# A change to a kernel

A Trainium2 kernel in Tile. Each change is traced through the code before it is run; then its result is given, and at the end why.

## The inputs

From the reference program:

~~~python
kernel_name = 'mk_adj_preln_d4_adj_128_3893f7'
~~~

The reference program's inputs, by name, type and shape:

~~~text
x: float32 [2708, 128]
adj: float32 [2708, 2708]
L1_gnn_msg_w: float32 [128, 256]
L1_gnn_msg_b: float32 [128]
L1_gnn_upd_w: float32 [128, 256]
L1_gnn_upd_b: float32 [128]
L1_gnn_ln_w: float32 [128]
L1_gnn_ln_b: float32 [128]
L2_gnn_W_msg: float32 [128, 128]
L2_gnn_b_msg: float32 [128]
L2_gnn_W_ih: float32 [384, 128]
L2_gnn_W_hh: float32 [384, 128]
L2_gnn_b_ih: float32 [384]
L2_gnn_b_hh: float32 [384]
L3_gnn_ff0_w: float32 [2, 128, 128]
L3_gnn_ff1_w: float32 [2, 128, 128]
L3_gnn_attn_w: float32 [2, 256]
L3_gnn_g1: float32 [128]
L3_gnn_b1: float32 [128]
L3_gnn_g2: float32 [128]
L3_gnn_b2: float32 [128]
~~~

## The kernel

This version passes the check below. Parts that the changes do not touch are left out, as marked.

~~~python
from contextlib import ExitStack
import concourse.bass as bass
import concourse.tile as tile
from concourse import mybir
from concourse._compat import with_exitstack
from concourse.masks import make_identity
F32 = mybir.dt.float32
BF16 = mybir.dt.bfloat16
AF = mybir.ActivationFunctionType
ALU = mybir.AluOpType
AX = mybir.AxisListType
U16 = mybir.dt.uint16
I32 = mybir.dt.int32
U8 = mybir.dt.uint8
PSUM = bass.MemoryType.PSUM
P = 128
N = 2708
D = 128
NT = (N + P - 1) // P
FULL = N // P
TAIL = N - FULL * P
CH = 512
CHUNKS = [(c, min(CH, N - c)) for c in range(0, N, CH)]
# ... lines 24 to 28 left out
NB = (N + JB - 1) // JB
S = 8
E = P
GROUPS = [(t, min(4, NT - t)) for t in range(0, NT, 4)]
# ... lines 33 to 38 left out
def listed_layers(ctx: ExitStack, tc: tile.TileContext, x, adj, w, out, flag):
    nc = tc.nc
    const = ctx.enter_context(tc.tile_pool(name="const", bufs=1))
    small = ctx.enter_context(tc.tile_pool(name="small", bufs=3))
    dram = ctx.enter_context(tc.tile_pool(name="dram", bufs=1, space=bass.MemoryType.DRAM))
    wdram = ctx.enter_context(tc.tile_pool(name="wdram", bufs=2, space=bass.MemoryType.DRAM))
    ps = ctx.enter_context(tc.tile_pool(name="ps", bufs=2, space=PSUM))
    def bank(name):
        return ps.tile([P, CH], F32, tag="ps", name=name)
    xs = const.tile([P, NT, D], F32, name="xs")
    h = const.tile([P, NT, D], F32, name="hs")
    adjT = dram.tile([P, NT, N], F32, name="adjT")
    nc.vector.memset(xs[:, NT - 1, :], 0.0)
    nc.sync.dma_start(xs[:, 0:4, :], x[0 : 4 * P, :].rearrange("(t p) d -> p t d", p=P))
    def load_rest():
        for t, k in GROUPS[1:-1]:
# ... lines 55 to 57 left out
    ident = const.tile([P, P], F32, name="ident")
    make_identity(nc, ident)
# ... lines 60 to 63 left out
    def load_columns(pool, name):
        k = w[name].shape[0] // P
        t = pool.tile([P, k], F32, name=name)
        nc.sync.dma_start(t, w[name].rearrange("(k p) -> p k", p=P), allow_slow_non_contiguous=True)
        return t
    def load_rows(pool, name):
        t = pool.tile([P, w[name].shape[0]], F32, name=name)
        nc.sync.dma_start(t, w[name].partition_broadcast(P))
        return t
# ... lines 73 to 93 left out
    def scale_rows(dst, src, rstd, shift, func):
        for q in range(len(src)):
            nc.scalar.activation(dst[q], src[q], func, bias=shift[:, q : q + 1], scale=rstd[:, q : q + 1])
# ... lines 97 to 101 left out
    def span(t, k):
        return t * P, min(k * P, N - t * P)
    def turn(dst, p, rows, k, first=0, copy=None):
        for q in range(k):
            m = size(first + q)
            nc.tensor.transpose(p[:, q * P : q * P + m], rows(q)[0:m, :], ident[0:m, 0:m])
        n = span(first, k)[1]
        (copy or nc.vector.tensor_copy)(dst, p[:, 0:n])
# ... lines 110 to 112 left out
    keep = lists.enter_context(tc.tile_pool(name="keep", bufs=1))
    val = keep.tile([P, NT, NB, S], F32, name="val")
    col = keep.tile([P, NT, NB, S], U16, name="col")
    own = keep.tile([P, NT], F32, name="own")
# ... lines 117 to 127 left out
    nc.gpsimd.tensor_copy(ident_h, ident)
    part = keep.tile([P, 1], F32, name="part")
    nc.gpsimd.iota(part, [[0, 1]], base=0, channel_multiplier=1, allow_small_or_imprecise_dtypes=True)
    before = keep.tile([P, P], BF16, name="before")
# ... lines 132 to 139 left out
    for q in range(2):
        nc.gpsimd.tensor_copy(xb[q][:, :, 4 * S : 4 * S + R], part.unsqueeze(1).to_broadcast([P, NB, R]))
# ... lines 142 to 147 left out
    hT = sumT
    with tc.tile_pool(name="l0c", bufs=1) as fix:
        offdiag = fix.tile([P, P], F32, name="offdiag")
        nc.vector.tensor_scalar(offdiag, ident, -1.0, 1.0, ALU.mult, ALU.add)
        sums = fix.tile([P, NT, len(GROUPS)], F32, name="sums")
        nc.gpsimd.memset(sums, 1.0)
        RT = NT - 4
        flat = fix.tile([P, 4, RT], F32, name="flat")
        shifts, ve, rstd, tmp = (flat[:, q, :] for q in range(4))
# ... lines 157 to 161 left out
        def sum_squares(pool):
            for t in range(4, NT):
                junk = pool.tile([P, D], F32, name="junk")
                nc.scalar.activation(
                    junk, xs[:, t, :], AF.Square, bias=shifts[:, t - 4 : t - 3], accum_out=ve[:, t - 4 : t - 3]
# ... lines 167 to 174 left out
        def normal_rows(g):
            t, k = GROUPS[g]
            scale_rows(tiles_of(h, t, k), tiles_of(xs, t, k), rstd[:, t - 4 :], shifts[:, t - 4 :], AF.Relu)
        with (
            tc.tile_pool(name="l0", bufs=2) as rows,
            tc.tile_pool(name="l0k", bufs=2) as pool,
            tc.tile_pool(name="l0t", bufs=8) as turned,
            tc.tile_pool(name="l0p", bufs=1, space=PSUM) as acc,
        ):
            accs = [acc.tile([P, CH], F32, name=f"acc{c}") for c in range(len(CHUNKS))]
# ... lines 185 to 192 left out
            def list_row_tile(n):
# ... lines 194 to 205 left out
                nc.gpsimd.tensor_tensor(marks[n][:, 0:m], a[:, d0 : d0 + m], ident[:, 0:m], ALU.mult)
# ... lines 207 to 219 left out
            def sign_sums(n):
# ... lines 221 to 223 left out
                dg = marks.pop(n)[:, 0:m]
                nc.scalar.activation(dg, dg, AF.Copy, accum_out=own[:, n : n + 1])
# ... lines 226 to 232 left out
            def turn_blocks(gi, j):
                g0, gk = GROUPS[gi]
                i0, iw = span(g0, gk)
                k = size(j)
                p = bank("p_T")
                for q in range(gk):
                    m = size(g0 + q)
                    nc.tensor.transpose(
                        p[0:k, q * P : q * P + m], sets[gi][0:m, q, j * P : j * P + k], ident[0:m, 0:m]
                    )
                aT = turned.tile([P, CH], F32, name="aT")
                nc.scalar.activation(aT[0:k, 0:iw], p[0:k, 0:iw], AF.Copy, accum_out=sums[0:k, j, gi : gi + 1])
                nc.sync.dma_start(adjT[0:k, j, i0 : i0 + iw], aT[0:k, 0:iw])
            with tc.manual_schedule():
# ... lines 247 to 250 left out
                for gi, (g0, gk) in enumerate(GROUPS):
# ... lines 252 to 262 left out
                    for j in range(NT):
                        turn_blocks(gi, j)
                        now = len(steps) * (j + 1) // NT if gk == 4 else min(len(steps), j + 1)
                        for step in steps[done:now]:
                            if not ahead:
                                aggregate_rows(*step)
                        done = now
# ... lines 270 to 276 left out
                        if j == NT - 2 and gi + 1 < len(GROUPS):
# ... lines 278 to 281 left out
                for ci, (c, cw) in enumerate(CHUNKS):
                    copy = nc.vector.tensor_copy if ci % 2 == 0 else nc.scalar.copy
                    copy(sumT[:, c : c + cw], accs[ci][:, 0:cw])
        deg = fix.tile([P, 3, NT], F32, name="deg")
        dsum, lim, fin = (deg[:, q, :] for q in range(3))
        nc.vector.reduce_sum(dsum, sums, AX.X)
        nc.vector.reciprocal(inv, dsum)
        nc.vector.tensor_scalar(lim, inv, FMAX, -FMAX, ALU.min, ALU.max)
        nc.vector.tensor_tensor(fin, lim, inv, ALU.is_equal)
        nc.vector.tensor_tensor(inv, lim, fin, ALU.mult)
    W_msgT, W_ihT, W_hhT = load(late, "W_msgT"), load(late, "W_ihT"), load(late, "W_hhT")
    b_msg, b_ih, b_hh = load_columns(late, "b_msg"), load_columns(late, "b_ih"), load_columns(late, "b_hh")
    ff0T, ff0, ff1T = load(late, "ff0T"), load(late, "ff0"), load(late, "ff1T")
    attn = load_columns(late, "attn")
    gain1, shift1, gain2, shift2 = (load_columns(late, v) for v in ("g1", "b1", "g2", "b2"))
    gate_b = late.tile([P, 2], F32, name="gate_b")
    half_b = late.tile([P, 1], F32, name="half_b")
    NX = 2 * D + 4
    w_x = late.tile([P, NX], F32, name="w_x")
    def late_weights():
        nc.vector.tensor_tensor(gate_b, b_ih[:, 0:2], b_hh[:, 0:2], ALU.add)
        nc.vector.tensor_scalar(gate_b, gate_b, 0.5, None, ALU.mult)
        nc.vector.tensor_scalar(half_b, b_hh[:, 2:3], 0.5, None, ALU.mult)
        nc.vector.tensor_copy(w_x[:, 0 : 2 * D], ff0T)
        for k in range(2):
            p = bank("p_w")[:, 0:2]
            nc.tensor.matmul(p, ff0[:, k, :], attn[:, 2 * k : 2 * k + 2], start=True, stop=True)
            nc.vector.tensor_copy(w_x[:, 2 * D + k : 2 * D + k + 1], p[:, 1:2])
            nc.vector.tensor_copy(w_x[:, 2 * D + 2 + k : 2 * D + 3 + k], p[:, 0:1])
    with (
        tc.tile_pool(name="l1c", bufs=1) as fix,
        tc.tile_pool(name="l1i", bufs=2) as work,
        tc.tile_pool(name="l1w", bufs=1) as once,
        tc.tile_pool(name="l1s", bufs=4) as selpool,
        tc.tile_pool(name="l1b", bufs=3) as three,
        tc.tile_pool(name="l1q", bufs=2) as putpool,
        tc.tile_pool(name="l1y", bufs=2, space=PSUM) as ypool,
        tc.tile_pool(name="l1m", bufs=2, space=PSUM) as mpool,
        tc.tile_pool(name="l1p", bufs=1, space=PSUM) as acc,
        tc.tile_pool(name="l1r", bufs=1, space=PSUM) as rpool,
    ):
# ... lines 323 to 331 stand in the diff
            nc.vector.tensor_tensor(rest, src, dst[0], ALU.subtract)
            nc.scalar.copy(dst[1], rest)
            nc.gpsimd.tensor_tensor(dst[2], rest, dst[1], ALU.subtract)
        state = {}
        def count_rows(t):
            some = work.tile([P, NB, S], BF16, name="some")
            nc.vector.tensor_scalar(some, val[:, t, :, :], 0.0, None, ALU.is_gt)
            with nc.allow_low_precision("counts up to 8"):
                nc.vector.reduce_sum(rows_n[:, t, :], some, AX.X)
        def compare(dst, numbers, op):
            nc.vector.tensor_tensor(
                dst.rearrange("p b (x r) -> p b x r", r=R),
                count_h.rearrange("p (x r) -> p x r", r=R).unsqueeze(1).to_broadcast([P, NB, P // R, R]),
                numbers.unsqueeze(2).to_broadcast([P, NB, P // R, R]),
                op,
            )
        def load_late(t):
            units = late_blocks[(t - 1) * AT_ONCE : t * AT_ONCE] if t > 0 else []
            if not units:
                return
            cols = work.tile([P, AT_ONCE, JB], F32, name="cols_a")
            state["late", t] = []
            for i, (n, b) in enumerate(units):
                m, k = size(n), width(b)
                nc.sync.dma_start(cols[0:m, i, 0:k], adj[n * P : n * P + m, b * JB : b * JB + k])
                state["late", t].append((n, b, cols[0:m, i, 0:k]))
        def list_late(t):
            units = state.pop(("late", t), [])
            for n, b, a in units:
                nc.vector.max(val[0 : size(n), n, b, :], a)
            for n, b, a in units:
                nc.vector.max_index(col[0 : size(n), n, b, :], val[0 : size(n), n, b, :], a)
        def rank(t):
            p = rpool.tile([P, CH], F32, tag="r", name="p_r")
            nc.tensor.matmul(p[:, 0:NB], before, rows_n[:, t, :], start=True, stop=True)
            nc.vector.tensor_copy(ends[:, t, :], p[:, 0:NB])
            nc.vector.tensor_copy(ends4, p[:, 0:NB].unsqueeze(2).to_broadcast([P, NB, R]))
        def describe(t):
            x = xb[t % 2]
            rest = once.tile([P, NB, S], F32, name="v_r")
            split([x[:, :, q * S : (q + 1) * S] for q in range(3)], val[:, t, :, :], rest)
# ... lines 373 to 383 left out
        def fetch(t, half):
# ... lines 385 to 391 left out
            nc.scalar.copy(
# ... lines 393 to 395 left out
        def place(t):
            st = state[t]
            lead = st["lead"]
            slot = work.tile([P, NB], F32, name="slot")
            nc.vector.tensor_scalar(slot, lead[:, :, R], part, -1.0, ALU.subtract, ALU.mult)
            hot = once.tile([P, NB, S], F32, name="hot")
            nc.vector.tensor_tensor(
                hot,
                count[:, 0:S].unsqueeze(1).to_broadcast([P, NB, S]),
                slot.unsqueeze(2).to_broadcast([P, NB, S]),
                ALU.is_equal,
            )
            picked = once.tile([P, NB, 4, S], F32, name="picked")
            for half, y in enumerate(st.pop("ys")):
                bs = slice(half * HB, (half + 1) * HB)
                nc.vector.tensor_tensor(
                    picked[:, bs, :, :],
                    y[:, :, 0 : 4 * S].rearrange("p b (q s) -> p b q s", s=S),
                    hot[:, bs, :].unsqueeze(2).to_broadcast([P, HB, 4, S]),
# ... lines 415 to 417 left out
            where = work.tile([P, NB], BF16, name="where")
            with nc.allow_low_precision("column numbers"):
                nc.vector.tensor_reduce(where, picked[:, :, 3, :], AX.X, ALU.max)
            nc.vector.reduce_sum(value, picked[:, :, 0:3, :], AX.XY)
            mine = work.tile([P, NB, P], BF16, name="mine")
            compare(mine, lead[:, :, 0:R], ALU.is_equal)
            st["value"], st["where"], st["mine"] = value, where, mine
        def put_values(t):
            st = state[t]
            for q, n in enumerate((HP, NB - HP)):
                st["put", q] = putpool.tile([P, n, P], F32, name=f"put{q}")
            for b in range(HP):
                nc.gpsimd.tensor_scalar(
                    st["put", 0][:, b, :], st["mine"][:, b, :], st["value"][:, b : b + 1], None, ALU.mult
                )
        def put_more(t, k):
            st = state[t]
            for b in range(HP + (NB - HP) * (k - 1) // (GB - 1), HP + (NB - HP) * k // (GB - 1)):
                nc.scalar.activation(
                    st["put", 1][:, b - HP, :], st["mine"][:, b, :], AF.Identity, scale=st["value"][:, b : b + 1]
                )
        def pass_on(t):
            st = state[t]
            p = rpool.tile([P, 2 * CH], BF16, tag="r", name="p_w")
            nc.tensor.transpose(p[0:NB, 0:E], st.pop("where"), ident_h)
            turned = work.tile([NB, E], BF16, name="where_T")
            nc.scalar.copy(turned, p[0:NB, 0:E])
            passed = wdram.tile([NB, E], BF16, name="passed")
            nc.sync.dma_start(passed, turned)
            st["spread"] = once.tile([P, NB, E], BF16, name="spread")
            nc.sync.dma_start(
                st["spread"].rearrange("p b e -> p (b e)"), passed.rearrange("b e -> (b e)").partition_broadcast(P)
            )
        def columns(t):
            st = state[t]
# ... lines 453 to 491 stand in the diff
            for b in range(b0, b0 + n):
                kb = width(b)
                for q in range(3):
                    nc.tensor.matmul(
                        p[:, b - b0, :], st["sel"][:, b, :], s3[:, q, t % 2, :], start=(q == 0), stop=False
                    )
                for q in range(3):
                    nc.tensor.matmul(
                        p[:, b - b0, :], st["cols"][0:kb, b, :], d3[0:kb, b, q, :], start=False, stop=(q == 2)
                    )
            st["p", k] = p
        def activate(t, k):
            n = min(4, NB - 4 * k)
            g = three.tile([P, 4, D], F32, name="g1")
            nc.scalar.activation(g[:, 0:n, :], state[t].pop(("p", k))[:, 0:n, :], AF.Gelu)
            state[t]["g", k] = g
        def gather(t, k):
            st = state[t]
            m = size(t)
            if k == 0 and t % 4 == 0:
                aggs[t // 4] = acc.tile([P, 4, P], F32, name="agg1")
            agg = aggs[t // 4][:, t % 4, 0:m]
# ... lines 514 to 526 stand in the diff
                aggs[g] = once.tile([D, 4, P], F32, name="aggT")
                if m < P:
                    nc.scalar.copy(aggs[g][:, 0 : k - 1, :], p[:, 0 : k - 1, :])
# ... lines 530 to 535 stand in the diff
            t, k = GROUPS[g]
            if step == 0:
                u = work.tile([P, 4, D], F32, name="u1")
                p = rpool.tile([P, CH], F32, tag="r", name="p_u")
                agg = aggs.pop(g)
                if size(t + k - 1) < P:
                    nc.vector.memset(u[:, k - 1, :], 0.0)
                for q in range(k):
                    m, c = size(t + q), (t + q) * P
                    pq = p[0:m, q * D : (q + 1) * D]
                    nc.tensor.matmul(pq, hT[:, c : c + m], upd_wT[:, 0, :], start=True, stop=False)
                    nc.tensor.matmul(pq, agg[:, q, 0:m], upd_wT[:, 1, :], start=False, stop=True)
                pv = p.rearrange("p (t d) -> p t d", t=4)
                bv = upd_b.unsqueeze(1).to_broadcast([P, 4, D])
                whole = k if size(t + k - 1) == P else k - 1
                nc.vector.tensor_tensor(u[:, 0:whole, :], pv[:, 0:whole, :], bv[:, 0:whole, :], ALU.add)
                if whole < k:
                    nc.vector.tensor_tensor(u[0:TAIL, whole, :], pv[0:TAIL, whole, :], upd_b[0:TAIL, :], ALU.add)
                ups[g] = [u]
            u = ups[g][0]
            rows = tiles_of(u, 0, k)
            if step == 1:
                nc.scalar.activation(u[:, 0:k, :], u[:, 0:k, :], AF.Gelu)
            if step == 2:
                nc.vector.tensor_tensor(u[:, 0:k, :], u[:, 0:k, :], h[:, t : t + k, :], ALU.add)
                ups[g].append(moments(rows, "n1u"))
            if step in (3, 6):
                ups[g].append(factors(*ups[g].pop()))
            if step == 4:
                scale_rows(rows, rows, *ups[g].pop(), AF.Identity)
                for v, op in ((ln_w, ALU.mult), (ln_b, ALU.add)):
                    nc.gpsimd.tensor_tensor(u[:, 0:k, :], u[:, 0:k, :], v.unsqueeze(1).to_broadcast([P, k, D]), op)
            if step == 5:
                nc.vector.tensor_tensor(xs[:, t : t + k, :], xs[:, t : t + k, :], u[:, 0:k, :], ALU.add)
                ups[g].append(moments(tiles_of(xs, t, k), "n2"))
            if step == 7:
                scale_rows(tiles_of(h, t, k), tiles_of(xs, t, k), *ups[g].pop(), AF.Relu)
                ups.pop(g)
        def updates(t):
            for g, (first, k) in enumerate(GROUPS):
                step = t - (first + k + 1)
                if 0 <= step < STEPS:
                    update(g, step)
        GB = (NB + 3) // 4
        def period(t, between=()):
            now, c, b, a = (0 <= t + q < NT for q in range(4))
            last = 0 <= t - 1 < NT
            if c and not between:
                put_values(t + 1)
            for k in range(GB):
                for step in between[k : k + 1]:
                    step()
                if now:
                    combine(t, k)
                    activate(t, k)
                if k < 2:
                    if last:
                        gather(t - 1, GB - 2 + k)
                    if k == 0 and c:
                        pass_on(t + 1)
                    if k == 1 and a:
                        rank(t + 3)
                    if k == 1 and last:
                        close_tile(t - 1)
                elif now:
                    gather(t, k - 2)
                if k in (1, 2) and b:
# ... lines 603 to 608 stand in the diff
                    if a:
                        select_rows(t + 3)
                    if now and t + 4 < NT:
                        count_rows(t + 4)
                    updates(t)
                if k > 0 and c:
                    put_more(t + 1, k)
                if k == 3 and c:
                    columns(t + 1)
                if k == 3 and b:
                    place(t + 2)
                if k == 4 and a:
                    finish_rows(t + 3)
                if k == 4:
                    load_late(t + 1)
                if k == GB - 1:
                    list_late(t)
        def spread_sums(g):
            t, k = GROUPS[g]
            p = mpool.tile([P, 4, D], F32, name="p_m")
            for q in range(k):
                m = size(t + q)
                nc.tensor.transpose(p[0:m, q, :], sumT[:, (t + q) * P : (t + q) * P + m], ident)
            state["p", g] = p
        def enter(g):
            t, k = GROUPS[g]
            p = state.pop(("p", g))
            for q in range(k):
                m = size(t + q)
                nc.vector.scalar_tensor_tensor(
                    xs[0:m, t + q, :], p[0:m, q, :], inv[0:m, t + q : t + q + 1], xs[0:m, t + q, :],
                    op0=ALU.mult, op1=ALU.add,
                )
            state["m", g] = moments(tiles_of(xs, t, k), "n1")
        def rows(g):
            t, k = GROUPS[g]
            scale_rows(tiles_of(h, t, k), tiles_of(xs, t, k), *factors(*state.pop(("m", g))), AF.Relu)
        def turn_rows(g):
            t, k = GROUPS[g]
            c, n = span(t, k)
            turn(hT[:, c : c + n], bank("p_h1"), lambda q: h[:, t + q, :], k, t, nc.scalar.copy)
        def blocks_of(g):
            return 4 * g, min(4, NB - 4 * g)
        def destinations(g):
            b0, bn = blocks_of(g)
            p = bank("p_d")
            pv = p.rearrange("p (b d) -> p b d", b=4)
            for b in range(b0, b0 + bn):
                k = width(b)
                nc.tensor.matmul(pv[0:k, b - b0, :], hT[:, b * JB : b * JB + k], msg_wT[:, 1, :], start=True, stop=True)
            whole = bn if width(b0 + bn - 1) == JB else bn - 1
            state["d", g] = [
                (pv[0:k, q0:q1, :], [d3[0:k, b0 + q0 : b0 + q1, q, :] for q in range(3)], q0, q1, k)
                for q0, q1, k in ((0, whole, JB), (whole, bn, width(NB - 1)))
                if q1 > q0
            ]
# ... lines 665 to 671 stand in the diff
                nc.scalar.copy(dst[1], r)
                nc.gpsimd.tensor_tensor(dst[2], r, dst[1], ALU.subtract)
        def fetch_both(t):
            for half in range(2):
                fetch(t, half)
        def put_rest(t):
            for k in range(1, GB):
                put_more(t, k)
        with tc.manual_schedule():
            for step, n in (
                (spread_sums, 0), (spread_sums, 1), (rank, 0), (enter, 0),
                (select_rows, 0), (describe, 0), (enter, 1), (spread_sums, 2), (rows, 0), (turn_rows, 0),
# ... lines 684 to 690 stand in the diff
                (split_destinations, 3), (put_values, 0), (destinations, 4), (put_rest, 0), (finish_rows, 2),
            ):
                step(n)
            def fourth():
                split_destinations(4)
                destinations(5)
            def fifth():
                split_destinations(5)
                put_values(1)
            period(0, (fourth, fifth))
            for t in range(1, NT + 1):
                period(t)
            for t in range(NT + 1, NT + 1 + STEPS):
                updates(t)
        lost = fix.tile([P, 3, NT], F32, name="lost1")
        nc.vector.reduce_sum(lost[:, 0, :], rows_n, AX.X)
        nc.vector.tensor_scalar(lost[:, 1, :], own, 0.0, None, ALU.is_gt)
        nc.vector.tensor_scalar(lost[:, 2, :], own, 0.0, None, ALU.is_lt)
        nc.vector.tensor_tensor(lost[:, 0, :], lost[:, 0, :], lost[:, 1, :], ALU.add)
        nc.vector.tensor_tensor(lost[:, 0, :], lost[:, 0, :], lost[:, 2, :], ALU.subtract)
        nc.vector.tensor_tensor(lost[:, 0, :], lost[:, 0, :], total, ALU.not_equal)
        nc.vector.reduce_sum(flag, lost[:, 0, :], AX.X)
        over = fix.tile([P, 2], F32, name="over1")
        many = once.tile([P, NT, NB], BF16, tag="picked", name="many")
        nc.vector.tensor_tensor(many, ends, rows_n, ALU.add)
        nc.vector.tensor_scalar(many, many, float(E), None, ALU.is_gt)
        nc.vector.reduce_sum(over[:, 0:1], many, AX.XY)
        nc.vector.tensor_scalar(many, val[:, :, :, S - 1], 0.0, None, ALU.is_gt)
        nc.vector.reduce_sum(over[:, 1:2], many, AX.XY)
        for q in range(2):
            nc.vector.tensor_tensor(flag, flag, over[:, q : q + 1], ALU.add)
    lists.close()
    l3 = ctx.enter_context(tc.tile_pool(name="l3", bufs=1))
    h3 = l3.tile([P, NT, D], F32, name="h3")
    mask = l3.tile([P, NT, N], U8, name="mask")
# ... lines 726 to 731 left out
    nc.vector.tensor_copy(ident_8, ident)
# ... lines 733 to 751 left out
    def weigh(run, unit, pool):
        c, n = span(*run)
# ... lines 754 to 761 left out
    def products(run, numbers, pool, ahead, before=None):
# ... lines 763 to 794 left out
    def banks_of(run, numbers):
        return [
            accs.tile([P, CH], F32, tag=f"acc{b}", name="att")[:, 0 : 3 * (D + 1)].rearrange("p (s d) -> p s d", s=3)
# ... lines 798 to 811 left out
    def evacuate(run, banks):
# ... lines 813 to 819 left out
        while s < 2 * rn:
# ... lines 821 to 826 left out
            copy = nc.vector.tensor_copy if s // 3 % 3 == 2 else nc.scalar.copy
            copy(res[0:m, s : s + k, :], banks[s // 3][0:m, s % 3 : s % 3 + k, :])
# ... lines 829 to 831 left out
    def close(run, sums, first):
        res, inv3, whole = sums
        k0 = min(2, run[1] - first)
        t0 = run[0] + first
        n = 2 * k0
        att = out_pool.tile([P, 4, D], F32, name="att_s")
        for s in range(n):
            i = s % 2 * run[1] + first + s // 2
# ... lines 840 to 849 left out
        scale_rows(rows, rows, *factors(*mv), AF.Identity)
        yield 4
        p = bank("p_aT")
        for s in range(n):
            nc.tensor.transpose(p[:, s * P : (s + 1) * P], att[:, s, :], ident)
        spend(0.25 * n)
        zT = out_pool.tile([P, 4, P], F32, name="z4T")
        nc.scalar.activation(
            zT[:, 0:n, :], p.rearrange("p (s i) -> p s i", s=4)[:, 0:n, :], AF.Identity, bias=shift2, scale=gain2
# ... lines 859 to 869 left out
        nc.scalar.activation(el, v, AF.Relu, scale=-1.0)
        nc.scalar.activation(po, v, AF.Relu, scale=0.5)
        nc.scalar.activation(el, el, AF.Exp, scale=-1.0)
# ... lines 873 to 885 left out
    def close_run(run, sums, apart=9):
        for first in range(0, run[1], 2):
            follow(close(run, sums, first))
            yield apart
    with (
        tc.tile_pool(name="l2a", bufs=3) as apool,
        tc.tile_pool(name="l2g", bufs=1) as pool,
        tc.tile_pool(name="l2z", bufs=2) as zpool,
        tc.tile_pool(name="l3v", bufs=4) as vpool,
        tc.manual_schedule(),
    ):
        def aggregate(t0, k0, pa, j0):
            c, n = span(t0, k0)
            jn = min(PIECE, NT - j0)
            a = apool.tile([P, PIECE, CH], F32, name="a2")
# ... lines 901 to 911 left out
            for j in range(j0, j0 + jn):
# ... lines 913 to 916 left out
                spend(n / CH)
                advance()
        def finish_chunk(t0, k0, pa):
            c, n = span(t0, k0)
            u = n / CH
            aggc = pool.tile([D, CH], F32, tag="t2", name="aggc")
            nc.scalar.copy(aggc[:, 0:n], pa[:, 0:n])
            hc = zpool.tile([D, CH], F32, name="hc")
            turn(hc[:, 0:n], bank("p_h2"), lambda q: h[:, t0 + q, :], k0, t0, nc.scalar.copy)
# ... lines 926 to 933 left out
            msg = pool.tile([D, CH], F32, name="msg")
            nc.scalar.activation(msg[:, 0:n], p[:, 0:n], AF.Relu, bias=b_msg[:, 0:1])
            prz = [accs.tile([P, CH], F32, tag=f"acc{2 + k}", name="p_rz") for k in range(2)]
            ph = accs.tile([P, CH], F32, tag="acc4", name="p_hn")
            pi = accs.tile([P, CH], F32, tag="acc5", name="p_in")
            nc.tensor.matmul(ph[:, 0:n], W_hhT[:, 2 * D : 3 * D], hc[:, 0:n], start=True, stop=True)
            half_n = pool.tile([D, CH], F32, tag="t1", name="half_n")
            nc.scalar.activation(half_n[:, 0:n], ph[:, 0:n], AF.Identity, bias=half_b, scale=0.5)
            for k in range(2):
                nc.tensor.matmul(prz[k][:, 0:n], W_hhT[:, k * D : (k + 1) * D], hc[:, 0:n], start=True, stop=False)
            gate = pool.tile([D, 2, CH], F32, name="gate")
            for k in range(2):
                nc.tensor.matmul(prz[k][:, 0:n], W_ihT[:, k * D : (k + 1) * D], msg[:, 0:n], start=False, stop=True)
                nc.scalar.activation(gate[:, k, 0:n], prz[k][:, 0:n], AF.Tanh, bias=gate_b[:, k : k + 1], scale=0.5)
            nc.tensor.matmul(pi[:, 0:n], W_ihT[:, 2 * D : 3 * D], msg[:, 0:n], start=True, stop=True)
            spend(7 * u)
            nn = pool.tile([D, CH], F32, tag="t2", name="nn")
# ... lines 951 to 954 left out
            nc.scalar.activation(nn[:, 0:n], nn[:, 0:n], AF.Tanh, bias=b_ih[:, 2:3])
            yield 2
            y = pool.tile([D, CH], F32, tag="t1", name="y2")
# ... lines 958 to 963 left out
            for q in range(k0):
                m = size(t0 + q)
                nc.tensor.transpose(p[0:m, q * D : (q + 1) * D], y[:, q * P : q * P + m], ident)
            spend(u)
            for q0, q1, m in ((0, whole, P), (whole, k0, TAIL)):
                if q1 > q0:
                    xv = xs[0:m, t0 + q0 : t0 + q1, :]
                    pv = p[0:m, q0 * D : q1 * D].rearrange("p (q d) -> p q d", d=D)
                    nc.vector.tensor_tensor(xv, xv, pv, ALU.add)
# ... lines 973 to 980 left out
            scale_rows(tiles_of(z, 0, k0), h_rows, *factors(*mv), AF.Identity)
            yield 4
            zT = zpool.tile([D, CH], F32, name="z3T")
            turn(
                zT[:, 0:n], bank("p_z"), lambda q: z[:, q, :], k0, t0,
                lambda dst, src: nc.scalar.activation(dst, src, AF.Identity, bias=shift1, scale=gain1),
# ... lines 987 to 989 left out
            for q in range(k0):
# ... lines 991 to 995 left out
                nc.scalar.activation(hv[0:m, t, :, D], p[0:m, 2 * D : 2 * D + 2], AF.Exp, scale=0.01)
                nc.scalar.activation(lift[0:m, t, :], p[0:m, 2 * D : 2 * D + 2], AF.Exp, scale=0.99)
                nc.scalar.copy(score[0:m, t, :], p[0:m, 2 * D : NX])
# ... lines 999 to 1005 left out
            nc.scalar.activation(
                own_e[:, 0 : 2 * k0].rearrange("p (k t) -> p k t", k=2),
                score[:, t0 : t0 + k0, 2:4].rearrange("p t k -> p k t"), AF.Exp, scale=-0.99,
# ... lines 1009 to 1011 left out
            nc.tensor.transpose(p[0 : 2 * k0, 0:P], own_e[:, 0 : 2 * k0], ident)
            turned = zpool.tile([8, P], F32, name="own_T")
            nc.scalar.copy(turned[0 : 2 * k0, :], p[0 : 2 * k0, 0:P])
            passed = wdram.tile([8, P], F32, name="own_d")
            nc.scalar.dma_start(passed[0 : 2 * k0, :], turned[0 : 2 * k0, :])
            yield 6
            for k in range(2):
                nc.scalar.dma_start(
                    row[:, k, c : c + n],
                    passed[k * k0 : (k + 1) * k0, :].rearrange("t i -> (t i)")[0:n].partition_broadcast(P),
                )
        for g, (t0, k0) in enumerate(GROUPS):
            pa = accs.tile([P, CH], F32, tag=f"acc{g % 2}", name="p_agg")
# ... lines 1025 to 1040 left out
    with tc.tile_pool(name="l3w", bufs=5) as wpool, tc.manual_schedule():
# ... lines 1042 to 1051 left out
def dense_layers(ctx: ExitStack, tc: tile.TileContext, x, adj, w, out):
    nc = tc.nc
    const = ctx.enter_context(tc.tile_pool(name="const", bufs=1))
    small = ctx.enter_context(tc.tile_pool(name="small", bufs=4))
    ps = ctx.enter_context(tc.tile_pool(name="ps", bufs=2, space=PSUM))
    def bank(name):
        return ps.tile([P, CH], F32, tag="ps", name=name)
# ... lines 1059 to 1065 left out
    ident = const.tile([P, P], F32, name="ident")
    make_identity(nc, ident)
    offdiag = const.tile([P, P], F32, name="offdiag")
    nc.vector.tensor_scalar(offdiag, ident, -1.0, 1.0, ALU.mult, ALU.add)
# ... lines 1070 to 1075 left out
    def load_columns(name):
        k = w[name].shape[0] // P
        t = const.tile([P, k], F32, name=name)
        nc.scalar.dma_start(t, w[name].rearrange("(k p) -> p k", p=P), allow_slow_non_contiguous=True)
        return t
    def load_rows(name):
        t = const.tile([P, w[name].shape[0]], F32, name=name)
        nc.scalar.dma_start(t, w[name].partition_broadcast(P))
        return t
    msg_wT, upd_wT = load_matrix("msg_wT"), load_matrix("upd_wT")
    W_msgT, W_ihT, W_hhT = load_matrix("W_msgT"), load_matrix("W_ihT"), load_matrix("W_hhT")
    ff0T, ff1T = load_matrix("ff0T"), load_matrix("ff1T")
    msg_b, b_msg = load_columns("msg_b"), load_columns("b_msg")
    b_ih, b_hh = load_columns("b_ih"), load_columns("b_hh")
    attn = load_columns("attn")
    upd_b, ln_w, ln_b = load_rows("upd_b"), load_rows("ln_w"), load_rows("ln_b")
    g1, b1, g2, b2 = load_rows("g1"), load_rows("b1"), load_rows("g2"), load_rows("b2")
    def over_groups(v, groups):
        return v.unsqueeze(1).to_broadcast([P, groups, D])
    def layer_norm(dst, src, groups, relu=False, gain=None, shift=None):
        with tc.tile_pool(name="ln", bufs=1) as pool:
# ... lines 1097 to 1102 left out
            nc.vector.tensor_tensor(xc, src, mean.unsqueeze(2).to_broadcast([P, groups, D]), ALU.add)
# ... lines 1104 to 1112 left out
            scale = rstd.unsqueeze(2).to_broadcast([P, groups, D])
            if relu:
                nc.vector.scalar_tensor_tensor(dst, xc, 0.0, scale, op0=ALU.max, op1=ALU.mult)
            elif gain is None:
                nc.vector.tensor_tensor(dst, xc, scale, ALU.mult)
            else:
                nc.vector.tensor_tensor(xc, xc, scale, ALU.mult)
                nc.vector.tensor_tensor(xc, xc, over_groups(gain, groups), ALU.mult)
                nc.vector.tensor_tensor(dst, xc, over_groups(shift, groups), ALU.add)
    def rows_to_T(dst, rows):
        for t0 in range(0, NT, 4):
            p = bank("p_rT")
            ts_ = range(t0, min(t0 + 4, NT))
            for k, t in enumerate(ts_):
                nc.tensor.transpose(p[:, k * P : k * P + size(t)], rows[0 : size(t), t, :], ident[0 : size(t), 0 : size(t)])
            c = min(4 * P, N - t0 * P)
            nc.vector.tensor_copy(dst[:, t0 * P : t0 * P + c], p[:, 0:c])
    def block_T(dst, src, n, evacuate):
        for t0 in range(0, NT, 4):
            p = bank("p_bT")
            ts_ = list(range(t0, min(t0 + 4, NT)))
            for k, t in enumerate(ts_):
                nc.tensor.transpose(p[0 : size(t), k * P : k * P + n], src[0:n, t * P : t * P + size(t)], ident[0:n, 0:n])
            pv = p.rearrange("p (k n) -> p k n", n=P)
            whole = sum(size(t) == P for t in ts_)
            evacuate(dst[:, t0 : t0 + whole, 0:n], pv[:, 0:whole, 0:n])
            if whole < len(ts_):
                evacuate(dst[0:TAIL, FULL, 0:n], pv[0:TAIL, whole, 0:n])
    layer_norm(h, xs, NT, relu=True)
    with tc.tile_pool(name="l0", bufs=3) as pool, tc.tile_pool(name="l0p", bufs=6, space=PSUM) as acc:
        G = 3
        for e0 in range(0, NT, G):
# ... lines 1145 to 1153 left out
            accs = [acc.tile([P, D + 1], F32, tag="acc", name="acc0") for _ in es]
# ... lines 1155 to 1174 left out
    layer_norm(h, xs, NT, relu=True)
    with tc.tile_pool(name="l1", bufs=1) as keep:
        hT = keep.tile([D, N], F32, name="hT1")
        sT = keep.tile([D, N], F32, name="sT")
        dT = keep.tile([D, N], F32, name="dT")
        agg = keep.tile([D, 2, N], F32, name="agg1")
        rows_to_T(hT, h)
        for c, n in CHUNKS:
            p = bank("p_s")
            nc.tensor.matmul(p[:, 0:n], msg_wT[:, 0, :], hT[:, c : c + n], start=True, stop=True)
            nc.scalar.activation(sT[:, c : c + n], p[:, 0:n], AF.Identity, bias=msg_b[:, 0:1])
            p = bank("p_d")
            nc.tensor.matmul(p[:, 0:n], msg_wT[:, 1, :], hT[:, c : c + n], start=True, stop=True)
            nc.vector.tensor_copy(dT[:, c : c + n], p[:, 0:n])
        with (
            tc.tile_pool(name="l1a", bufs=1) as apool,
            tc.tile_pool(name="l1s", bufs=2) as spool,
            tc.tile_pool(name="l1r", bufs=3) as rpool,
            tc.tile_pool(name="l1g", bufs=3) as gpool,
            tc.tile_pool(name="l1p", bufs=2, space=PSUM) as bpool,
        ):
            for t in range(NT):
# ... lines 1197 to 1204 left out
                for r0 in range(0, m, 4):
                    rows = rpool.tile([P, N], BF16, name="rows")
                    for q in range(4):
                        nc.sync.dma_start(rows[32 * q : 32 * q + 3, :], parts[r0 + q : r0 + q + 1, :, :])
                    for q in range(4):
                        i = t * P + r0 + q
                        g = gpool.tile([P, N], F32, name="g")
                        nc.scalar.activation(g, dT, AF.Gelu, bias=sT[:, i : i + 1])
                        for s in range(2):
                            b = bpool.tile([P, 3 * CH], F32, name="b")
                            for c in range(0, HALF, CH):
                                n = min(CH, HALF - c)
# ... lines 1217 to 1224 left out
                            nc.vector.scalar_tensor_tensor(
                                gh, b[:, 0:HALF], 1.0, gh, op0=ALU.mult, op1=ALU.mult,
                                accum_out=agg[:, s, i : i + 1],
                            )
        nc.vector.tensor_tensor(agg[:, 0, :], agg[:, 0, :], agg[:, 1, :], ALU.add)
        u = keep.tile([P, NT, D], F32, name="u1")
        nc.vector.memset(u[:, NT - 1, :], 0.0)
        for t in range(NT):
            m, c = size(t), t * P
            p = bank("p_u")
            nc.tensor.matmul(p[0:m, 0:D], hT[:, c : c + m], upd_wT[:, 0, :], start=True, stop=False)
            nc.tensor.matmul(p[0:m, 0:D], agg[:, 0, c : c + m], upd_wT[:, 1, :], start=False, stop=True)
            nc.vector.tensor_tensor(u[0:m, t, :], p[0:m, 0:D], upd_b[0:m, :], ALU.add)
        nc.scalar.activation(u, u, AF.Gelu)
        nc.vector.tensor_tensor(u, u, h, ALU.add)
        layer_norm(u, u, NT, gain=ln_w, shift=ln_b)
        nc.vector.tensor_tensor(xs, xs, u, ALU.add)
    layer_norm(h, xs, NT, relu=True)
    with tc.tile_pool(name="l2", bufs=1) as keep:
        hT = keep.tile([D, N], F32, name="hT2")
        aggT = keep.tile([D, N], F32, name="agg2")
        rows_to_T(hT, h)
        bias = keep.tile([P, 2], F32, name="bias2")
        nc.vector.tensor_tensor(bias, b_ih[:, 0:2], b_hh[:, 0:2], ALU.add)
        with (
            tc.tile_pool(name="l2a", bufs=3) as apool,
            tc.tile_pool(name="l2t", bufs=2) as tpool,
            tc.tile_pool(name="l2p", bufs=2, space=PSUM) as acc,
        ):
            for t in range(NT):
# ... lines 1255 to 1258 left out
                block_T(aT, a, m, nc.vector.tensor_copy if t % 2 else nc.scalar.copy)
# ... lines 1260 to 1263 left out
                nc.vector.tensor_copy(aggT[:, t * P : t * P + m], p[:, 0:m])
        with tc.tile_pool(name="l2g", bufs=2) as pool, tc.tile_pool(name="l2q", bufs=1, space=PSUM) as gates:
            for c, n in CHUNKS:
                hc = hT[:, c : c + n]
                p = bank("p_m")
                nc.tensor.matmul(p[:, 0:n], W_msgT, aggT[:, c : c + n], start=True, stop=True)
                msg = pool.tile([P, CH], F32, name="msg")
                nc.scalar.activation(msg[:, 0:n], p[:, 0:n], AF.Relu, bias=b_msg[:, 0:1])
                rz = []
                for k in range(2):
                    p = gates.tile([P, CH], F32, name=f"p_rz{k}")
                    nc.tensor.matmul(p[:, 0:n], W_ihT[:, k * D : (k + 1) * D], msg[:, 0:n], start=True, stop=False)
                    nc.tensor.matmul(p[:, 0:n], W_hhT[:, k * D : (k + 1) * D], hc, start=False, stop=True)
                    gate = pool.tile([P, CH], F32, name=f"gate{k}")
                    nc.scalar.activation(gate[:, 0:n], p[:, 0:n], AF.Sigmoid, bias=bias[:, k : k + 1])
                    rz.append(gate)
                r, z = rz
                pi = gates.tile([P, CH], F32, name="p_in")
                nc.tensor.matmul(pi[:, 0:n], W_ihT[:, 2 * D : 3 * D], msg[:, 0:n], start=True, stop=True)
                ph = gates.tile([P, CH], F32, name="p_hn")
                nc.tensor.matmul(ph[:, 0:n], W_hhT[:, 2 * D : 3 * D], hc, start=True, stop=True)
                nn = pool.tile([P, CH], F32, name="nn")
# ... lines 1286 to 1289 left out
                nc.scalar.activation(nn[:, 0:n], nn[:, 0:n], AF.Tanh, bias=b_ih[:, 2:3])
                y = pool.tile([P, CH], F32, name="y2")
# ... lines 1292 to 1294 left out
                for k in range((n + P - 1) // P):
# ... lines 1296 to 1298 left out
                    nc.tensor.transpose(p[0:m, 0:D], y[:, k * P : k * P + m], ident)
                    nc.vector.tensor_tensor(xs[0:m, t, :], xs[0:m, t, :], p[0:m, 0:D], ALU.add)
    layer_norm(h, xs, NT, relu=True)
    with tc.tile_pool(name="l3", bufs=1) as keep:
# ... lines 1303 to 1307 left out
        with tc.tile_pool(name="l3n", bufs=1) as pre:
# ... lines 1309 to 1317 left out
            for k in range(2):
                hhT = pre.tile([D, N], F32, name="hhT")
                for c, n in CHUNKS:
# ... lines 1321 to 1324 left out
                    nc.scalar.copy(hhT[:, c : c + n], p[:, 0:n])
                spread = pre.tile([P, P], F32, name="spread")
                nc.vector.tensor_copy(spread, attn[:, 2 * k + 1 : 2 * k + 2].to_broadcast([P, P]))
# ... lines 1328 to 1338 left out
        with (
            tc.tile_pool(name="l3a", bufs=2) as apool,
            tc.tile_pool(name="l3e", bufs=3) as epool,
            tc.tile_pool(name="l3t", bufs=2) as tpool,
            tc.tile_pool(name="l3p", bufs=2, space=PSUM) as acc,
        ):
            for t in range(NT):
# ... lines 1346 to 1351 left out
                for k in range(2):
# ... lines 1353 to 1362 left out
                    nc.scalar.activation(ev, ev, AF.Identity, bias=s)
                    nc.vector.scalar_tensor_tensor(ev, ev, 0.01, ev, op0=ALU.mult, op1=ALU.max)
                    nc.scalar.activation(ev, ev, AF.Exp, bias=low, accum_out=total)
                    nc.vector.reciprocal(inv, total)
                    eT = tpool.tile([P, NT, P], F32, name="eT")
                    block_T(eT, e, m, nc.scalar.copy)
# ... lines 1369 to 1379 left out
        with tc.tile_pool(name="l3o", bufs=3) as pool:
            for t in range(NT):
                m = size(t)
                p = bank("p_aT")
                for k in range(2):
                    nc.tensor.transpose(p[:, k * P : k * P + m], att[0:m, t, k, :], ident[0:m, 0:m])
# ... lines 1386 to 1406 left out
def kernel(**inputs):
# ... lines 1408 to 1415 left out
    laid_out = {
        "x": inputs["x"],
        "adj": inputs["adj"],
        "msg_wT": halves_T(inputs["L1_gnn_msg_w"]),
        "msg_b": inputs["L1_gnn_msg_b"],
# ... lines 1421 to 1446 left out
    with tile.TileContext(nc) as tc:
        with tc.tile_pool(name="flag", bufs=1) as pool:
# ... lines 1449 to 1451 left out
            with tc.tile_pool(name="flagp", bufs=1, space=PSUM) as one:
# ... lines 1453 to 1462 left out
~~~

## The check

Each version is built for the chip and then run in the instruction-level simulator with its race detector on. The run must end, and the outputs must be finite and agree with the reference within bounds. A version can fail by a data race, a semaphore race, a deadlock, NaN or inf, wrong values, a read of memory that it has not written, or a refusal by the build. The simulator fills memory that was never written with NaN and refuses most reads of bytes that still belong to an earlier tile. Tile gives a tile its slot at its first write; tiles of one tag take their slots in the order in which the code first writes them, while other ready work may be reordered; a deadlock over slots is found when the kernel is built.

## Change 1, to the kernel above

~~~diff
--- before.py
+++ after.py
@@ -323,9 +323,10 @@
         msg_wT, upd_wT = load(fix, "msg_wT"), load(fix, "upd_wT")
         upd_b, ln_w, ln_b = load_rows(fix, "upd_b"), load_rows(fix, "ln_w"), load_rows(fix, "ln_b")
         msg_b = load_rows(fix, "msg_b")
-        src_self = fix.tile([P, 2, D], F32, name="src_self")
-        nc.vector.tensor_copy(src_self[:, 0, :], msg_wT[:, 0, :])
-        nc.vector.tensor_tensor(src_self[:, 1, :], msg_wT[:, 0, :], msg_wT[:, 1, :], ALU.add)
+        msg_b1 = fix.tile([P, 1], F32, name="msg_b1")
+        nc.sync.dma_start(msg_b1, w["msg_b"].rearrange("(k p) -> p k", p=P), allow_slow_non_contiguous=True)
+        w_self = fix.tile([P, D], F32, name="w_self")
+        nc.gpsimd.tensor_tensor(w_self, msg_wT[:, 0, :], msg_wT[:, 1, :], ALU.add)
         d3 = fix.tile([P, NB, 3, D], BF16, name="d3")
         def split(dst, src, rest):
             nc.scalar.copy(dst[0], src)
@@ -453,39 +454,54 @@
             st["cols"] = work.tile([P, NB, E], BF16, name="cols")
             nc.vector.tensor_scalar(st["cols"], st.pop("spread"), part, None, ALU.is_equal)
         own_rows, aggs = {}, {}
+        own_dram = dram.tile([NT, P], F32, name="own_dram")
+        def turn_own(_):
+            p = rpool.tile([P, CH], F32, tag="r", name="p_own")
+            nc.tensor.transpose(p[0:NT, 0:P], own, ident)
+            turned = once.tile([NT, P], F32, name="own_T1")
+            nc.scalar.copy(turned, p[0:NT, 0:P])
+            nc.sync.dma_start(own_dram, turned)
+        def load_own(g):
+            t, k = GROUPS[g]
+            n = span(t, k)[1]
+            own_cols[g] = once.tile([P, CH], F32, name="own_b")
+            nc.sync.dma_start(
+                own_cols[g][:, 0:n],
+                own_dram[t : t + k, :].rearrange("t i -> (t i)")[0:n].partition_broadcast(P),
+            )
+        def self_messages(g):
+            c, n = span(*GROUPS[g])
+            p = rpool.tile([P, CH], F32, tag="r", name="p_self")
+            nc.tensor.matmul(p[:, 0:n], w_self, hT[:, c : c + n], start=True, stop=True)
+            selfs[g] = once.tile([D, CH], F32, name="gs")
+            nc.scalar.activation(selfs[g][:, 0:n], p[:, 0:n], AF.Gelu, bias=msg_b1)
+        def weigh_selfs(g):
+            n = span(*GROUPS[g])[1]
+            nc.gpsimd.tensor_tensor(selfs[g][:, 0:n], selfs[g][:, 0:n], own_cols.pop(g)[:, 0:n], ALU.mult)
+        own_cols, selfs = {}, {}
         def sources(k):
             p = rpool.tile([P, CH], F32, tag="r", name="p_s")
-            pv = p.rearrange("p (t c d) -> p t c d", t=2, c=2)
-            sb = once.tile([P, 2, 2, D], F32, name="sb")
+            pv = p[:, 0 : 2 * D].rearrange("p (t d) -> p t d", t=2)
+            sb = once.tile([P, 2, D], F32, name="sb")
             m = size(2 * k + 1)
             if m < P:
-                nc.vector.memset(sb[:, 1, :, :], 0.0)
+                nc.vector.memset(sb[:, 1, :], 0.0)
             for q in range(2):
                 c, mq = (2 * k + q) * P, size(2 * k + q)
-                nc.tensor.matmul(
-                    p[0:mq, q * 2 * D : (q + 1) * 2 * D], hT[:, c : c + mq],
-                    src_self.rearrange("p c d -> p (c d)"), start=True, stop=True,
-                )
-            bv = msg_b.unsqueeze(1).to_broadcast([P, 2, D])
+                nc.tensor.matmul(pv[0:mq, q, :], hT[:, c : c + mq], msg_wT[:, 0, :], start=True, stop=True)
             if m == P:
-                bv = msg_b.unsqueeze(1).unsqueeze(1).to_broadcast([P, 2, 2, D])
-                nc.vector.tensor_tensor(sb, pv, bv, ALU.add)
+                nc.vector.tensor_tensor(sb, pv, msg_b.unsqueeze(1).to_broadcast([P, 2, D]), ALU.add)
             else:
                 for q in range(2):
                     mq = size(2 * k + q)
-                    nc.vector.tensor_tensor(sb[0:mq, q, :, :], pv[0:mq, q, :, :], bv[0:mq, :, :], ALU.add)
+                    nc.vector.tensor_tensor(sb[0:mq, q, :], pv[0:mq, q, :], msg_b[0:mq, :], ALU.add)
             s3 = three.tile([P, 3, 2, D], BF16, name="s3")
             rest = once.tile([P, 2, D], F32, name="s_r")
-            split([s3[:, q, :, :] for q in range(3)], sb[:, :, 0, :], rest)
-            gs = three.tile([P, 2, D], F32, name="gs")
-            nc.scalar.activation(gs, sb[:, :, 1, :], AF.Gelu)
-            for q in range(2):
-                t = 2 * k + q
-                nc.scalar.activation(gs[:, q, :], gs[:, q, :], AF.Identity, scale=own[:, t : t + 1])
-            own_rows[k] = s3, gs
+            split([s3[:, q, :, :] for q in range(3)], sb, rest)
+            own_rows[k] = s3
         def combine(t, k):
             st = state[t]
-            s3 = own_rows[t // 2][0]
+            s3 = own_rows[t // 2]
             b0 = 4 * k
             n = min(4, NB - b0)
             p = mpool.tile([P, 4, D], F32, name="p_m")
@@ -514,13 +530,11 @@
             g = st.pop(("g", k))
             for b in range(4 * k, min(4 * k + 4, NB)):
                 put = (st["put", 0][:, b, 0:m] if b < HP else st["put", 1][:, b - HP, 0:m])
-                nc.tensor.matmul(agg, g[:, b - 4 * k, :], put, start=(b == 0), stop=False)
+                nc.tensor.matmul(agg, g[:, b - 4 * k, :], put, start=(b == 0), stop=(b == NB - 1))
         def close_tile(t):
             state.pop(t)
             m = size(t)
             g = t // 4
-            gs = own_rows[t // 2][1]
-            nc.tensor.matmul(aggs[g][:, t % 4, 0:m], gs[0:m, t % 2, :], ident[0:m, 0:m], start=False, stop=True)
             first, k = GROUPS[g]
             if t == first + k - 1:
                 p = aggs[g]
@@ -530,6 +544,9 @@
                     nc.scalar.copy(aggs[g][:, k - 1, 0:m], p[:, k - 1, 0:m])
                 else:
                     nc.scalar.copy(aggs[g][:, 0:k, :], p[:, 0:k, :])
+                n = span(first, k)[1]
+                flat = aggs[g].rearrange("d t i -> d (t i)")[:, 0:n]
+                nc.gpsimd.tensor_tensor(flat, flat, selfs.pop(g)[:, 0:n], ALU.add)
         STEPS = 8
         ups = {}
         def update(g, step):
@@ -603,6 +620,12 @@
                     fetch(t + 2, k - 1)
                 if k == 1 and a:
                     describe(t + 3)
+                if k == 2 and now and t % 4 == 1:
+                    self_messages(t // 4)
+                if k == GB - 1 and now and t % 4 == 1:
+                    weigh_selfs(t // 4)
+                if k == 2 and now and t % 4 == 0:
+                    load_own(t // 4)
                 if k == 2:
                     if now and t % 2 == 0 and t + 2 < NT:
                         sources(t // 2 + 1)
@@ -665,7 +688,7 @@
             for src, dst, q0, q1, k in state["d", g]:
                 nc.scalar.copy(dst[0], src)
         def split_destinations(g):
-            rest = once.tile([P, 4, D], F32, tag="sb", name="d_r")
+            rest = once.tile([P, 4, D], F32, tag="aggT", name="d_r")
             for src, dst, q0, q1, k in state.pop(("d", g)):
                 r = rest[0:k, q0:q1, :]
                 nc.vector.tensor_tensor(r, src, dst[0], ALU.subtract)
@@ -684,7 +707,7 @@
                 (rows, 1), (destinations, 0), (turn_rows, 1),
                 (finish_rows, 0), (fetch_both, 0), (rank, 1), (enter, 2), (spread_sums, 3), (select_rows, 1),
                 (split_destinations, 0), (destinations, 1), (describe, 1), (rows, 2), (turn_rows, 2),
-                (place, 0), (pass_on, 0), (sources, 0), (enter, 3), (spread_sums, 4), (split_destinations, 1),
+                (place, 0), (pass_on, 0), (turn_own, 0), (sources, 0), (enter, 3), (spread_sums, 4), (split_destinations, 1),
                 (destinations, 2), (rows, 3), (turn_rows, 3), (finish_rows, 1), (fetch_both, 1), (enter, 4),
                 (spread_sums, 5), (columns, 0), (place, 1), (split_destinations, 2), (destinations, 3), (rows, 4),
                 (turn_rows, 4), (enter, 5), (rank, 2), (select_rows, 2), (rows, 5), (turn_rows, 5), (describe, 2),
~~~

### Trace

1. The hunks in order.
- (a) `src_self` goes. `msg_b1` [P,1] and `w_self` [P,D] enter pool `fix`.
- (b) `own_dram` [22,128] enters pool `dram`. `turn_own`, `load_own`, `self_messages` and `weigh_selfs` are added, using PSUM tag `r` and `once` tags `own_T1`, `own_b`, `gs`.
- (c) `sources` shrinks `sb` to [P,2,D], drops the old `gs`, and `own_rows[k]` is now `s3` alone.
- (d) `gather` puts `stop` at `b == NB - 1`, and `close_tile` loses its matmul.
- (e) `close_tile` adds `selfs` into the SBUF `aggT`.
- (f) `period` gains three calls.
- (g) `d_r` moves from tag `sb` to tag `aggT`.
- (h) `(turn_own, 0)` joins the prologue.

2. Constants: NT = 22, FULL = 21, TAIL = 20. GROUPS are (0,4), (4,4), (8,4), (12,4), (16,4), (20,2). The prologue and period 0 call `destinations` for g = 0..5 with four blocks each, so NB lies in 21..24 and GB = 6. The line defining JB is left out, but these calls fix the range.

3. New operands of (a). `msg_b` has D = 128 entries, because it is added over D after a row broadcast, so `"(k p) -> p k"` gives [128,1] and fills `msg_b1`. `w_self` is a GpSimd add of two F32 SBUF slices of `msg_wT`, with no PSUM operand. Both are legal and are written before any reader.

4. Does the transposed formula compute the same message? The old block formed h_i @ (W0 + W1) + b as rows, then Gelu, times own[i], and an identity matmul placed it at agg[d,i]. The new matmul has stationary `w_self` [d,d'] and moving `hT[:, c:c+n]`, so p[d',i] is that same product, already transposed. Its bias is per partition d', which is `msg_b1`. Activation computes func(scale * in + bias), so Gelu(p + b) agrees. The width is 512 F32 at most, exactly one 2 KiB bank.

5. `turn_own` transposes `own` [128,22] into p[0:22,0:128] with F32 identity. Can a bad tail entry spoil it? The transpose takes all 128 partitions, so a NaN in own[20:128,21] would land in row 21. The writer is `nc.scalar.activation(dg, dg, AF.Copy, accum_out=own[:, n : n + 1])` on all partitions. Its input is `a[:, d0 : d0 + m] * ident[:, 0:m]`, also on all partitions. For n = 21, m = 20, rows 20..127 of ident[:, 0:20] are zero, so finite `a` gives zero. The fill of `a`'s tail rows is in left-out lines. The passing version already reads those rows of `a` on GpSimd and sums them into `own`, where NaN on the way would already count as a failure. Finite values follow.

6. DRAM trip. `own_dram` rows 0..21 are written by one DMA from `turned` [22,128]. The Trainium skill says two DMAs through one engine are not ordered and the completion semaphore is needed. Both touch one tracked pool tile, and Tile inserts that wait. `load_own(5)` reads [20:22], which is 256 values cut to n = min(256, 2708 - 2560) = 148, and it fills `own_b[:, 0:148]`. `load_own(0)` reads 512. Everything read was written.

7. Timing of the group calls.
- g = 0: `load_own` in period 0 at k = 2, `self_messages` in period 1 at k = 2, `weigh_selfs` in period 1 at k = 5, and the pop in `close_tile(3)` in period 4 at k = 1.
- g = 2: periods 8, 9, 9, then `close_tile(11)` in period 12.
- g = 5: periods 20, 21, 21, then `close_tile(21)` in period 22, where `last` holds.

No key is missing. Single slots: `own_b` is last read in period 4g+1 and next written in 4g+4. `gs` is last read in 4g+4 and next written in 4g+5. No slot cycle arises. `own_cols, selfs = {}, {}` is executed before any call.

8. PSUM tag `r` has one slot. In period 5 at k = 2, `self_messages(1)` is matmul then Gelu, and `updates(5)` then takes `p_u` for group 0. Each user is evacuated by instructions coded before the next user's first write, so the queues cannot wait in a circle. `turn_own` sits between `pass_on` and `sources` in the same way.

9. Accumulation group of (d). gather(t, 0..3) runs in period t, and gather(t, 4), gather(t, 5) in period t+1 at k = 0 and 1. The last block NB-1 is in gather(t, 5), so `stop` falls on the final matmul. The next tile's `start` is at k = 2, after that. The Trainium skill says `first_mm` clears the bits of the whole bank but leaves data, so finished neighbours survive. Dropping the identity matmul opens no overlap between groups.

10. `aggT` add. For g = 5, copies fill [:,0:1,:] and [:,1,0:20]. The flat range 0:148 is exactly 128 + 20. For other groups it is 0:512, all copied. `selfs` is valid on 0:n. GpSimd gets SBUF operands only and works per partition, so no other core's partitions are read. `update(g, 0)` comes at t = first + k + 1, one period after the close, and reads the same tile with a tracked dependency.

11. `sources`: pv = p[:, 0:256] viewed [P,2,128]. k = 0 writes both halves on 128 rows. k = 10 has m = 20: `memset` on sb[:,1,:], then adds on 128 and 20 rows. `split` therefore sees a full `sb`, shaped as s3[:, q, :, :]. `combine` now takes `own_rows[t // 2]` directly, matching the stored type.

12. Tag `aggT` holds `d_r` and `aggT`, both 2048 bytes. The last `d_r` use is `split_destinations(5)` inside period 0, and the first `aggT` write is in period 4. The order is clean.

13. Space per partition. Removed: 1024 (`src_self`), 3 x 1024 (`gs`), 1024 (`sb` from 2048 to 1024), together 5120. Added: 512 (`w_self`), 32 (`msg_b1` padded), 2048 (`own_b`), 512 (`own_T1`), 2048 (`gs`), together 5152. Growth is 32 bytes. The total cannot be formed from the printed lines.

14. `hT`, read by `self_messages` up to period 21, is last written by `turn_rows(5)` in the prologue; `updates` writes `h` and `xs` only. No stale or changed source.

15. Weighing: nothing found fails. The riskiest new access is the transpose of `own` including tail rows, closed by the full-partition `accum_out` over a product with zero identity rows. The 32-byte growth is a small remaining doubt. The forecast is a pass.

Verdict before the run: it passes the check (chance of passing: 87 in 100).

### Result

The version passed the check. It also gave the right result on a Trainium2 chip.

## Why change 1 passed

A near version deadlocked:

~~~text
DeadlockException: Deadlock detected!
Tile msg_b_2600 (needed by I-2601, InstDMACopy from kernel.py::67) is waiting for a slot of tag 'msg_b' (without tag= or offset=, a tile's tag is its name) of pool 'l1c' (bufs=1); all of that tag's slots are held by msg_b_2598.
Tile p_m_3586 (needed by I-3587, InstMatmult from kernel.py::509) is waiting for a slot of tag 'p_m' (without tag= or offset=, a tile's tag is its name) of pool 'l1m' (bufs=2); all of that tag's slots are held by p_m_3498, p_m_3547.
If the tiles on a line above must be live at the same time, raise bufs= for their tag or give some of them another tag.
  line 1468, in kernel: with tile.TileContext(nc) as tc:
~~~

From that version to this one:

~~~diff
--- before.py
+++ after.py
@@ -323,5 +323,7 @@
         msg_wT, upd_wT = load(fix, "msg_wT"), load(fix, "upd_wT")
         upd_b, ln_w, ln_b = load_rows(fix, "upd_b"), load_rows(fix, "ln_w"), load_rows(fix, "ln_b")
-        msg_b, msg_b1 = load_rows(fix, "msg_b"), load_columns(fix, "msg_b")
+        msg_b = load_rows(fix, "msg_b")
+        msg_b1 = fix.tile([P, 1], F32, name="msg_b1")
+        nc.sync.dma_start(msg_b1, w["msg_b"].rearrange("(k p) -> p k", p=P), allow_slow_non_contiguous=True)
         w_self = fix.tile([P, D], F32, name="w_self")
         nc.gpsimd.tensor_tensor(w_self, msg_wT[:, 0, :], msg_wT[:, 1, :], ALU.add)
~~~

The place where this change could most easily have broken is the second load of the bias. `msg_b = load_rows(fix, "msg_b")` already puts a tile named `msg_b` into pool `l1c`, which has `bufs=1`. The new per-partition copy is written as `msg_b1 = fix.tile([P, 1], F32, name="msg_b1")` with its own DMA, so it has its own tag and slot.

The near version called `load_columns(fix, "msg_b")`. That helper does `pool.tile([P, k], F32, name=name)`, so both tiles took tag `msg_b`. The message says so: `msg_b_2600`, needed by the DMA I-2601, waits for a slot held by `msg_b_2598`. The deciding rule is in the message itself: without `tag=` or `offset=` a tile's tag is its name.

The row copy cannot give the slot up, because `sources` reads `msg_b` up to k = 10, long after the column copy is due. `self_messages` already needs `bias=msg_b1` in period 1. The `p_m` line, with I-3587 waiting behind `p_m_3498` and `p_m_3547`, is likely the same blockage further down; the message does not spell out the chain. Tile found the cycle at build, so that version produced no program.

The rest holds as traced: transposed product with per-partition bias, full-partition `own`, and the `stop` on block NB - 1.

The trace in hindsight. The forecast was right. Steps 4, 5, 9 and 10 carry it: same message in transposed form, finite `own`, the closed group, and the flat add. Step 3 checked operands of `msg_b1` but never its tag, so the one risk the near run exposes was left unexamined.

Step 2 is false in "with four blocks each": `min(4, NB - 4 * g)` gives g = 5 only one to four; the range 21..24 and GB = 6 stand. Step 14 is false in "`updates` writes `h` and `xs` only": `update` also writes `u` and the PSUM tile `p_u`; none is `hT`.

Step 5 rested partly on left-out lines for the tail rows of `a`. The pass settles that doubt for the simulator and the 32-byte growth of step 13; the correct chip result is separate evidence.

To carry over. When a change loads the same weight a second time through a helper that names the tile after the weight, check whether both tiles fall into one tag of a `bufs=1` pool while the first is still to be read.
